# A change to a kernel

A Trainium2 kernel in Tile. Each change is traced through the code before it is run; then its result is given, and at the end why.

## The inputs

The reference program's inputs, by name, type and shape:

~~~text
x: float32 [4, 8, 512, 512]
L0_conv_Wq: float32 [512, 512]
L0_conv_bnq_g: float32 [512]
L0_conv_bnq_b: float32 [512]
L0_conv_bnq_m: float32 [512]
L0_conv_bnq_v: float32 [512]
L0_conv_Wk: float32 [512, 512]
L0_conv_bnk_g: float32 [512]
L0_conv_bnk_b: float32 [512]
L0_conv_bnk_m: float32 [512]
L0_conv_bnk_v: float32 [512]
L0_conv_Wv: float32 [512, 512]
L0_conv_bnv_g: float32 [512]
L0_conv_bnv_b: float32 [512]
L0_conv_bnv_m: float32 [512]
L0_conv_bnv_v: float32 [512]
L0_conv_Wp: float32 [512, 512]
L0_conv_bnp_g: float32 [512]
L0_conv_bnp_b: float32 [512]
L0_conv_bnp_m: float32 [512]
L0_conv_bnp_v: float32 [512]
L0_conv_bias_table: float32 [1023, 8]
L0_conv_gate_scale: float32 [512]
L0_conv_gate_shift: float32 [512]
L1_conv_w: float32 [8, 1, 13, 13]
L2_conv_weight: float32 [8, 8, 3, 3]
L2_conv_bias: float32 [8]
L3_conv_weight: float32 [8, 8, 3, 3]
L3_conv_bias: float32 [8]
~~~

## The kernel

This version passes the check below. Parts that the changes do not touch are left out, as marked.

~~~python
import math
from contextlib import ExitStack
import numpy as np
import concourse.bass as bass
import concourse.tile as tile
from concourse import bass_isa, mybir
from concourse._compat import with_exitstack
from concourse.masks import make_identity
F32 = mybir.dt.float32
BF16 = mybir.dt.bfloat16
F16 = mybir.dt.float16
F32R = mybir.dt.float32r
F8 = mybir.dt.float8e4
AF = mybir.ActivationFunctionType
ALU = mybir.AluOpType
AX = mybir.AxisListType
PSUM = bass.MemoryType.PSUM
P = 128
T, B, N, D, H = 4, 8, 512, 512, 8
DH = D // H
NC = N // P
SQ = 32
G = 4
PAIR = B // G
EPS = 1e-5
MAX_Q = 127.0
ROUND = 12582912.0
K1, R1 = 13, 6
PH, NV = 4, D // 4
W1_IN, W1_OUT = 28, 16
W1_N = N // W1_OUT
X1_R, X1_U = N + 2 * R1, (D + 2 * R1) // PH
SHIFTS = 4
# ... lines 34 to 36 left out
OCT, QUAD = 8, 4
HALF, QP = P // 2, P // 4
W2_N = N // W2_ROWS
N_PREP = W2_N // 2 + 1
N_3 = W2_N // 2 + 1
LAG = 2
RING = W2_N + 2 * LAG + 5
BN = [f"L0_conv_bn{n}_{s}" for n in "qkvp" for s in "gbmv"]
COLS = BN + ["L0_conv_gate_scale", "L0_conv_gate_shift"]
def shape_constants():
# ... lines 47 to 52 left out
    for d in range(K1):
        slide[d, np.arange(PH), W1_OUT - 1 + d, np.arange(PH)] = 1
    eye = np.zeros((P // PH, PH, SHIFTS, W1_OUT, PH), np.float32)
    for o in range(W1_OUT):
        for f in range(PH):
            eye[o + R1, (f + R1) % PH, (f + R1) // PH, o, f] = 1
    inside = (p // B != OCT - 1).astype(np.float32)[:, None]
    c128 = np.concatenate([block, same, ind, inside, eye.reshape(P, -1)], 1)
    def rows(n, first_out, slots):
        into = np.zeros((3, B, 2, n, n, B), np.float32)
        for o in range(n):
            for k in range(2):
                for i, row in enumerate(slots):
                    dy = row + k * n - (o + first_out) + 1
                    if 0 <= dy < 3:
                        into[dy, np.arange(B), k, o, i, np.arange(B)] = 1
        return into.reshape(3 * B, -1)
    c24 = np.concatenate([rows(OCT, 0, [*range(OCT - 1), -1]), rows(QUAD, 1, range(QUAD))], 1)
    return c128, slide.reshape(K1, -1), c24
@with_exitstack
def network(ctx: ExitStack, tc: tile.TileContext, i: dict, out: bass.AP):
    nc = tc.nc
    x_in = i["x"]
    x1d = [[tc.dram_tile([X1_R, PH * X1_U], F32, name=f"x1_{t}_{b}") for b in range(B)] for t in range(T)]
    x2d = [tc.dram_tile([N * B, D], F32, name=f"x2_{t}") for t in range(T)]
    const = ctx.enter_context(tc.tile_pool(name="const", bufs=1))
    small = ctx.enter_context(tc.tile_pool(name="small", bufs=2))
    block = const.tile([P, P], F32, name="block")
    nc.gpsimd.dma_start(block, i["c128"][:, :P])
    ident = const.tile([P, P], F32, name="ident")
    make_identity(nc, ident)
    n_half = PAIR * N * 2
    avg = const.tile([P, P], F32, name="avg")
    nc.vector.memset(avg, 1.0 / n_half)
    avg_quarter = const.tile([P, P], F32, name="avg_quarter")
    nc.vector.memset(avg_quarter, 0.5 / n_half)
    neg_half = const.tile([P, 4 * G], F32, name="neg_half")
    nc.vector.memset(neg_half, -0.5)
    def group_steps(stats, n_groups, n, mask, weights, psum, name, n_each=D // 2, bufs=2, then=None):
        mean, m2 = stats[:, :, :, 1], stats[:, :, :, 2]
        gs = [P, n_groups]
        buf = small.tile([P, n_groups, n], F32, tag="gbuf", name=f"gbuf_{name}")
        part_sum = small.tile(gs, F32, tag="gsum", name=f"gsum_{name}")
        m = small.tile(gs, F32, tag=f"gmean_{bufs}", name=f"gmean_{name}", bufs=bufs)
        r = small.tile(gs, F32, tag=f"grstd_{bufs}", name=f"grstd_{name}", bufs=bufs)
        masks = mask.unsqueeze(1).to_broadcast([P, n_groups, n]) if mask is not None else None
        def over_partitions(src):
            nc.vector.tensor_reduce(part_sum, src, AX.X, ALU.add)
            yield
            ps = psum.tile(gs, F32, tag="misc", name=f"gps_{name}")
            nc.tensor.matmul(ps, lhsT=weights, rhs=part_sum, start=True, stop=True)
            yield
            return ps
        if mask is None:
            nc.vector.tensor_copy(m, (yield from over_partitions(mean)))
        else:
            nc.vector.tensor_mul(buf, mean, masks)
            nc.vector.tensor_copy(m, (yield from over_partitions(buf)))
        if then is not None:
            then(m)
        nc.vector.tensor_sub(buf, mean, m.unsqueeze(2).to_broadcast([P, n_groups, n]))
        nc.vector.tensor_mul(buf, buf, buf)
        nc.vector.scalar_tensor_tensor(
            buf, m2, 1.0 / n_each, buf, op0=ALU.mult, op1=ALU.add
        )
        if mask is not None:
            nc.vector.tensor_mul(buf, buf, masks)
        nc.vector.tensor_scalar_add(r, (yield from over_partitions(buf)), EPS)
        nc.gpsimd.tensor_tensor(r, r, neg_half[:, :n_groups], op=ALU.pow)
        return m, r
    def group_stats(*args, **kwargs):
        steps = group_steps(*args, **kwargs)
        while True:
            try:
                next(steps)
            except StopIteration as end:
                return end.value
    r1 = const.tile([P, G, T], F32, name="r1")
    mr1 = const.tile([P, G, T], F32, name="mr1")
    band1d = tc.dram_tile([K1_P, W1_OUT * B * SHIFTS * PH], F32, name="band1d")
    w_sum = const.tile([P, B], F32, name="w_sum")
    def norm1(g, psum):
        m, r = group_stats(
            st1[g].rearrange("p t b c k (h z) -> p t (b c k h) z", z=3), T, PAIR * NC * 4, None,
            avg_quarter, psum, f"x1_{g}", n_each=D // 4,
        )
        nc.vector.tensor_copy(r1[:, g, :], r)
        nc.vector.tensor_mul(mr1[:, g, :], m, r)
    first = ctx.enter_context(ExitStack())
    shared = first.enter_context(tc.tile_pool(name="shared", bufs=1))
    st1 = [shared.tile([P, T, PAIR, NC, 2, 6], F32, name=f"st1_{g}") for g in range(2)] * 2
    with ExitStack() as s:
        head = layer0(
            s, tc, i, x_in, x1d, ident, block, avg, group_stats, st1, norm1, band1d, r1, w_sum, shared
        )
    def pool(name, bufs=1, **where):
        return tc.tile_pool(name=name, bufs=bufs, reuse_waits="tile", **where)
    late = ctx.enter_context(pool("late", side="right"))
    c_late = late.tile([P, P + G + 1], F32, name="c_late")
    nc.gpsimd.dma_start(c_late, i["c128"][:, P : 2 * P + G + 1])
    avg_same, ind, inside = c_late[:, :P], c_late[:, P : P + G], c_late[:, P + G :]
    nc.vector.tensor_scalar_mul(avg_same, avg_same, 1.0 / n_half)
    m2 = late.tile([P, T, G], F32, name="m2")
    r2 = late.tile([P, T, G], F32, name="r2")
    most = late.tile([P, G], F32, name="most")
    early = {
        "x": ctx.enter_context(pool("x2", 7, side="right")),
        "y": ctx.enter_context(pool("y2", 2, side="right")),
        "o": ctx.enter_context(pool("o3", 6, side="right")),
    }
    with ExitStack() as s:
        ps_1 = s.enter_context(pool("ps_2", space=PSUM))
        st2 = s.enter_context(pool("st2")).tile(
            [P, T, B, W1_N // 2 // N_PS1, 6], F32, name="st2"
        )
        layer1 = Layer1(
            s, tc, x1d, x2d, avg, group_steps, r1, mr1, st2, m2, r2, most, w_sum, head, ps_1, pool
        )
        layer1.group(0)
# ... lines 172 to 187 left out
):
    nc = tc.nc
    half_scale = 0.5 / math.sqrt(D)
    ps_mm = s.enter_context(tc.tile_pool(name="ps_mm", bufs=7, space=PSUM))
    ps_1 = s.enter_context(tc.tile_pool(name="ps_1", bufs=1, space=PSUM))
    wpool = s.enter_context(tc.tile_pool(name="w0", bufs=1))
    n_x1 = W1_N * X1_U
    wv = shared.tile([P, NC * D], F32, tag="v", name="w_v")
    wkq = shared.tile([P, max(2 * NC * D, n_x1)], F32, tag="kq", name="w_kq")
# ... lines 197 to 200 left out
    eye = shared.tile([K1_P, SHIFTS, M1], F32, name="eye")
    c_twice = {n: wpool.tile([P, D], F32, name=f"c2_{n}") for n in "vkp"}
    toep = [wpool.tile([P, H, 3, N // 2 + P], BF16, name=f"toep_{j}") for j in range(3)]
    wpT = [wpool.tile([P, NC, D], F32R, name=f"wp_{j}") for j in range(2)]
    cols = wpool.tile([P, len(COLS), NC], F32, name="cols")
    a_half = wpool.tile([P, 4, NC], F32, name="a_half")
    c_half = wpool.tile([P, 4, NC], F32, name="c_half")
    xp = s.enter_context(tc.tile_pool(name="x0", bufs=4))
    xqp = s.enter_context(tc.tile_pool(name="xq0", bufs=1))
    small0 = s.enter_context(tc.tile_pool(name="s0", bufs=4))
    x1p = s.enter_context(tc.tile_pool(name="x1p", bufs=2))
    state = s.enter_context(tc.tile_pool(name="state", bufs=1))
    work = s.enter_context(tc.tile_pool(name="work", bufs=1))
    def load_weights(n, engine):
        rows = i[f"wT_{n}"].rearrange("(q c a) e -> q a c e", c=NC, a=SQ)
        for q in range(P // SQ):
            engine.dma_start(wT[n][q * SQ : (q + 1) * SQ], rows[q])
    nc.scalar.dma_start(cols.rearrange("p a b -> p (a b)"), i["cols"])
    bn = cols[:, :16, :].rearrange("p (n s) c -> p n s c", s=4)
    def batch_norms():
        neg_half = wpool.tile([P, 4, NC], F32, name="nh0")
# ... lines 222 to 234 left out
    def as_rows_of(cols, rows):
        n = cols.shape[1]
        ps = ps_mm.tile([n, P], F32, tag="mm", name="ps_rows")
        nc.tensor.transpose(ps, cols, ident)
        nc.scalar.copy(rows[:n], ps)
        return rows[:n]
    def rows_of():
        return work.tile([P, 2, P], F32, tag="kvb", name="rows", bufs=2)
    def along_free(rows, j):
        n = rows.shape[0]
        ps = ps_mm.tile([P, D], F32, tag="mm", name="ps_free")
        for c in range(NC):
            at = NC * j + c
            nc.tensor.matmul(
                ps[:, c * P : (c + 1) * P], lhsT=ident[:n, at : at + 1].to_broadcast([n, P]),
                rhs=rows, start=True, stop=True,
            )
        return ps
    def phases(x):
        return x.rearrange("p (v g) -> p g v", g=PH)
    def prepare_in(n):
        j = "qkvp".index(n)
        scale = along_free(a_rows, j)
        for k in range(NC):
            nc.vector.tensor_mul(wT[n][:, k, :], wT[n][:, k, :], scale)
        return nc.scalar.mul(c_twice[n], along_free(c_rows, j), 2.0).ins
    n_h, n_u = N - 1, toep[0].shape[3]
    def split_bias():
        parts = tc.dram_tile([3, H * 3 * n_h], BF16, name="bias_parts")
        src = state.tile([3 * H, 2, n_h], F32, tag="h_o", name="bias_table")
        own, same = src[:, 0, :], src[:, 1, :]
        nc.vector.memset(same, 0.0)
        def rows(first):
            return bass.AP(i["table"].tensor, first * N // 2, [[2 * N - 1, H], [1, n_h]])
        for x, first in enumerate((1, 2, 0)):
            cut = slice(x * H, (x + 1) * H)
            nc.scalar.dma_start(own[cut], rows(first))
            if x > 0:
                nc.scalar.dma_start(same[cut], rows(1))
        nc.vector.tensor_sub(own, own, same)
        nc.vector.tensor_scalar_mul(own, own, math.sqrt(D))
        part = state.tile([3 * H, 3, n_h], BF16, tag="h_p", name="bias_part")
        for z in range(3):
            nc.vector.tensor_copy(part[:, z, :], own)
            if z < 2:
                nc.vector.tensor_sub(own, own, part[:, z, :])
        for x in range(3):
            nc.scalar.dma_start(
                bass.AP(
                    parts.tensor, parts.offset + x * n_h,
                    [[3 * n_h, H], [H * 3 * n_h, 3], [1, n_h]],
                ),
                part[x * H : (x + 1) * H],
            )
        return parts
    def prepare_bias(parts):
        for h in range(0, H, 2):
            for z in range(3):
                hankel = state.tile(
                    [P, 6, n_u], BF16, tag="h_o" if (h + z) % 2 else "h_p", name="hankel"
                )
                nc.scalar.dma_start(
                    hankel,
                    bass.AP(
                        parts.tensor, parts.offset + (z * H + h) * 3 * n_h,
                        [[1, P], [n_h, 6], [1, n_u]],
                    ),
                )
                nc.scalar.copy(
                    toep[z][:, h : h + 2].rearrange("p h x u -> p (h x) u"), hankel[:, :, ::-1]
                )
    def prepare_out():
        gate_scale, gate_shift = cols[:, 16, :], cols[:, 17, :]
        scale_wp = work.tile([P, 2, D], F32, tag="so8", name="scale_wp")
        scale, wp = scale_wp[:, 0, :], scale_wp[:, 1, :]
        nc.scalar.copy(scale, along_free(a_rows, 3))
        shift = ps_1.tile([P, NC], F32, tag="misc", name="shift")
        for k in range(NC):
            wp32 = work.tile([P, D], F32, tag="so", name="wp32", bufs=2)
            nc.scalar.dma_start(wp32, i["wT_p"][k * P : (k + 1) * P, :])
            for e in range(NC):
                nc.tensor.matmul(
                    shift[:, e : e + 1],
                    lhsT=wp32[:, e * P : (e + 1) * P],
                    rhs=gate_shift[:, k : k + 1],
                    start=k == 0 and e == 0,
                    stop=k == NC - 1,
                    skip_group_check=True,
                )
            nc.vector.scalar_tensor_tensor(
                wp.rearrange("p (g v) -> p g v", g=PH), phases(wp32),
                gate_scale[:, k : k + 1], phases(scale), op0=ALU.mult, op1=ALU.mult,
            )
            nc.scalar.copy(wpT[0][:, k, :], wp)
            nc.vector.tensor_sub(wp, wp, wpT[0][:, k, :].bitcast(F32))
            nc.scalar.copy(wpT[1][:, k, :], wp)
        c = c_half[:, 3, :]
        nc.vector.tensor_sub(c, shift, bn[:, 3, 2, :])
        nc.vector.tensor_mul(c, c, a_half[:, 3, :])
        nc.vector.scalar_tensor_tensor(c, bn[:, 3, 1, :], 0.5, c, op0=ALU.mult, op1=ALU.add)
        rows = rows_of()[:, 0]
        nc.scalar.mul(
            c_twice["p"].rearrange("p (g v) -> p g v", g=PH),
            phases(along_free(as_rows_of(c, rows), 0)), 2.0,
        )
    def load_x(b, t, name):
        got = []
        for c in range(NC):
            xt = xp.tile([P, D], F32, tag="x", name=f"{name}_{b}_{t}_{c}")
            nc.sync.dma_start(xt, x_in[t, b, c * P : (c + 1) * P, :])
            got.append(xt)
        return got
    def load_quarters(b, t):
        xt = xqp.tile([P, N // SQ, P], F32, tag="xq", name=f"xq_{b}_{t}")
        rows = x_in[t, b].rearrange("(j s) (q f) -> q s j f", s=SQ, f=P)
        for q in range(P // SQ):
            nc.sync.dma_start(xt[q * SQ : (q + 1) * SQ], rows[q])
        return xt
    def as_rows(xt):
        flat = xt.rearrange("p j f -> p (j f)")
        return [flat[:, c * D : (c + 1) * D] for c in range(NC)]
    def count(xt, stats, pair):
        for c in range(NC):
            nc.vector.bn_stats(stats[:, pair, c, :], xt[c])
    def norm_of(g, t, stats):
        return group_stats(
            stats.rearrange("p b c (h z) -> p (b c h) z", z=3).unsqueeze(1), 1, PAIR * NC * 2,
            None, avg, ps_1, f"x0_{g}_{t}", bufs=2 * T + 1,
        )
    def new_stats(g, t):
        return small0.tile([P, PAIR, NC, 6], F32, tag="st0", name=f"st0_{g}_{t}")
    def neuron_o(ps, j, t, spikes):
        scale, most = half_scale * 2**t, float(2**t)
        h = h_of["o"][:, j, :]
        v = work.tile([P, N], F32, tag="v", name="v_o", bufs=2)
        if t == 0:
            nc.scalar.mul(v, ps, scale)
        else:
            nc.vector.scalar_tensor_tensor(v, ps, scale, h, op0=ALU.mult, op1=ALU.add)
        nc.vector.tensor_scalar(spikes, v, most, None, op0=ALU.is_ge, saturate=False)
        if t < T - 1:
            nc.vector.scalar_tensor_tensor(h, v, most, v, op0=ALU.is_lt, op1=ALU.mult)
    def neuron_q(ps, c, t, spikes):
        a_col, c_col = a_half[:, 0, c : c + 1], c_half[:, 0, c : c + 1]
        h = h_of["q"][:, c, :]
        v = work.tile([P, N], F32, tag="v", name="v_q", bufs=2)
        if t == 0:
            nc.vector.tensor_scalar(v, ps, a_col, c_col, op0=ALU.mult, op1=ALU.add)
        else:
            nc.vector.scalar_tensor_tensor(v, ps, a_col, h, op0=ALU.mult, op1=ALU.add)
        nc.vector.tensor_scalar(spikes, v, 1.0, None, op0=ALU.is_ge, saturate=False)
        if t < T - 1:
            nc.vector.scalar_tensor_tensor(v, v, 1.0, v, op0=ALU.is_lt, op1=ALU.mult)
            nc.scalar.activation(h, v, AF.Identity, bias=c_col, scale=0.5)
    def potential(ps, n, c, t):
        before = c_twice[n] if t == 0 else h_of[n][:, c, :]
        v = work.tile([P, D], F32, tag="v", name=f"v_{n}", bufs=2)
        op = nc.vector.scalar_tensor_tensor(v, before, 0.5, ps, op0=ALU.mult, op1=ALU.add)
        potentials.append(op.ins)
        return v
    def keep(v, n, c, t):
        if t < T - 1:
            h = h_of[n][:, c, :]
            nc.vector.scalar_tensor_tensor(h, v, 1.0, v, op0=ALU.is_lt, op1=ALU.mult)
            nc.gpsimd.tensor_add(h, h, c_twice[n])
    def transposed(xt, k):
        xk = work.tile([P, N], F32, tag="xn", name="xn", bufs=5)
        nc.vector.transpose(
            xk.rearrange("p (j s) -> p j s", s=SQ), xt[:, :, k * SQ : (k + 1) * SQ]
        )
        return xk
    def new_spikes():
        return {
            "q": work.tile([P, NC, 2, N], F8, tag="q", name="q"),
            "v": work.tile([P, NC, H, 2, DH], F8, tag="vtok", name="vtok"),
            "both": work.tile([P, 2, H, 2, DH], F8, tag="both", name="both"),
            "kvb": [],
        }
    def project_in(n, c, xn, got, t):
        ps = ps_mm.tile([P, D], F32, tag="mm", name="ps_in")
        cut = slice(c * P, (c + 1) * P)
        for k in range(NC):
            lhsT, rhs = (wT["q"][:, k, cut], xn[k]) if n == "q" else (xn[k][:, cut], wT[n][:, k, :])
            mm = nc.tensor.matmul(ps, lhsT=lhsT, rhs=rhs, start=k == 0, stop=k == NC - 1)
        if n == "q":
            neuron_q(ps, c, t, got["q"][:, c, t % 2, :])
        else:
            v = potential(ps, n, c, t)
            out, own = got["k"][:, c, :], v
            if n == "v":
                out, own = got["v"][:, c, :, t % 2, :], v.rearrange("p (h e) -> p h e", e=DH)
            nc.vector.tensor_scalar(out, own, 1.0, None, op0=ALU.is_ge, saturate=False)
            keep(v, n, c, t)
        return mm.ins
    def keys_values(got, t):
        k, v, two = got["k"], got["v"], t % 2
        nc.vector.tensor_tensor(
            got["both"][:, :, :, two, :], v[:, :2, :, two, :], v[:, 2:, :, two, :], op=ALU.add,
            saturate=False,
        )
        kv = ps_mm.tile([P, NC, P], F32, tag="mm", name="ps_kv")
        for j in range(NC):
            for c in range(NC):
                nc.tensor.matmul(
                    kv[:, j, :], lhsT=k[:, c, j * P : (j + 1) * P],
                    rhs=v[:, c, 2 * j : 2 * j + 2, two, :],
                    start=j == 0 and c == 0, stop=c == NC - 1, skip_group_check=True,
                )
        kvb = work.tile([P, NC, P], F16, tag="kvb", name="kvb", bufs=2)
        nc.vector.tensor_mul(kvb, kv, block.unsqueeze(1).to_broadcast([P, NC, P]))
        got["kvb"].append(kvb)
    def attend(got, t):
        q, v, both = got["q"], *(
            got[n].rearrange("p c h t e -> p c h (t e)") for n in ("v", "both")
        )
        spikes = work.tile([P, NC, 2, N], F8, tag="so8", name="so8")
        half = N // 2
        common, own = {}, {}
        def biased(out, src, h, x, start):
            for c in range(2):
                u = P * (1 - c)
                for z in range(3):
                    nc.tensor.matmul(
                        out, lhsT=src[:, c, h, :], rhs=toep[z][:, h, x, u : u + half],
                        start=start and c == 0 and z == 0, stop=c == 1 and z == 2,
                        skip_group_check=True,
                    )
        def shared_part(j):
            common[j] = ps_mm.tile([P, 2, half], F32, tag="mm", name="ps_x")
            for two in range(2):
                biased(common[j][:, two, :], both, 2 * j + two, 0, two == 0)
        def own_part(h):
            own[h] = ps = ps_mm.tile([P, 2, half], F32, tag="mm", name="ps_own")
            nc.scalar.copy(
                ps, common[h // 2][:, h % 2, :].unsqueeze(1).to_broadcast([P, 2, half])
            )
            biased(ps[:, 0, :], v[:, 2:], h, 1, False)
            biased(ps[:, 1, :], v[:, :2], h, 2, False)
        def finish(j):
            ps = [ps_mm.tile([P, N], F32, tag="mm", name=f"ps_f{a}") for a in range(2)]
            for two in range(2):
                rows = own[2 * j + two].rearrange("p a n -> p (a n)")
                for a in range(2):
                    nc.scalar.copy(
                        ps[a][two * DH : (two + 1) * DH, :], rows[a * DH : (a + 1) * DH, :]
                    )
            for a in range(2):
                nc.tensor.matmul(
                    ps[a], lhsT=got["kvb"][a][:, j, :], rhs=q[:, j, a, :], start=False, stop=True,
                    skip_group_check=True,
                )
                neuron_o(ps[a], j, t + a, spikes[:, j, a, :])
        shared_part(0)
        own_part(0)
        for j in range(NC):
            if j + 1 < NC:
                shared_part(j + 1)
            own_part(2 * j + 1)
            if j + 1 < NC:
                own_part(2 * j + 2)
            finish(j)
        return spikes
    def project_out(so, c, xt, b, t):
        dst = x1d[t][b]
        last = D + 2 * R1 - 1
        ps = ps_mm.tile([P, D], F32, tag="mm", name="ps_out")
        tokens = work.tile([P, NC, P], F32R, tag="so", name="so", bufs=2)
        nc.scalar.copy(tokens, so[:, :, t % 2, c * P : (c + 1) * P])
        for k in range(NC):
            for z in range(2):
                nc.tensor.matmul(
                    ps, lhsT=tokens[:, k, :], rhs=wpT[z][:, k, :],
                    start=k == 0 and z == 0, stop=k == NC - 1 and z == 1,
                )
        v = potential(ps, "p", c, t)
        x1 = x1p.tile([P, PH, X1_U], F32, tag="x1", name=f"x1s_{b}_{t}_{c}")
        by_phase = xt.rearrange("p (v g) -> p g v", g=PH)
        for z in range(2):
            f, u = (2 * z + R1) % PH, (2 * z + R1) // PH
            own = x1[:, f : f + 2, u : u + NV]
            two = slice(2 * z, 2 * z + 2)
            nc.vector.scalar_tensor_tensor(
                own, v.rearrange("p (g v) -> p g v", g=PH)[:, two, :], 1.0,
                by_phase[:, two, :], op0=ALU.is_ge, op1=ALU.add,
            )
            nc.vector.bn_stats(st1[b // PAIR][:, t, b % PAIR, c, z, :], own)
        keep(v, "p", c, t)
        for f in range(PH):
            right = D + R1 + (f - R1 - D) % PH
            for first, end, mirror in ((f, R1, 2 * R1), (right, last + 1, 2 * (last - R1))):
                n = len(range(first, end, PH))
                u, fm, um = first // PH, (mirror - first) % PH, (mirror - first) // PH
                nc.gpsimd.tensor_copy(
                    x1[:, f, u : u + n], x1[:, fm, um - n + 1 : um + 1][:, ::-1]
                )
        flat = x1.rearrange("p f u -> p (f u)")
        at = R1 + c * P
        nc.gpsimd.dma_start(dst[at : at + P, :], flat)
        for n in range(R1):
            if c == 0:
                nc.scalar.dma_start(dst[n : n + 1, :], flat[R1 - n : R1 - n + 1, :])
            if c == NC - 1:
                row = P - 1 - R1 + n
                nc.scalar.dma_start(dst[X1_R - 1 - n : X1_R - n, :], flat[row : row + 1, :])
    steps = [(b, t) for b in range(B) for t in range(T)]
    last = len(steps) - 1
    norms, xs, xns = {}, {}, {}
    potentials = []
    def statistics(g, t, pair, xt):
        key = g, t
        if pair == 0:
            norms[key] = new_stats(g, t)
        count(xt, norms[key], pair)
        if pair == PAIR - 1:
            norms[key] = norm_of(g, t, norms[key])
    def transpose(n, k):
        if n <= last:
            b, t = steps[n]
            if k == 0:
                m, r = norms[b // PAIR, t]
                flat = xs[n].rearrange("p j f -> p (j f)")
                nc.vector.tensor_scalar(flat, flat, m, r, op0=ALU.subtract, op1=ALU.mult)
            xns.setdefault(n, []).append(transposed(xs[n], k))
            if k == NC - 1:
                del xs[n]
    def load(n):
        if n <= last:
            xs[n] = load_quarters(*steps[n])
    def next_group(n):
        g, j = divmod(n + 1, PAIR * T)
        if g + 1 < G:
            t, pair = divmod(j, PAIR)
            statistics(g + 1, t, pair, load_x((g + 1) * PAIR + pair, t, "xs"))
    def start_layer1():
        band = shared.tile([K1_P, W1_OUT, B, SHIFTS, PH], F32, tag="v", name="band1")
        nc.sync.dma_start(band.rearrange("p r c s o -> p (r c s o)"), band1d)
        x = shared.tile([K1_P, W1_N, X1_U], F32, tag="kq", name="x1_0_0")
        load_image(nc, x, x1d[0][0])
        bt = shared.tile([K1_P, SHIFTS, M1], F32, name="bt_0_0")
        image_bands(nc, bt, band, 0, r1[:, 0, 0:1], eye)
        return band, eye, x, bt
    normed = batch_norms()
    rows = rows_of()
    a_rows = as_rows_of(a_half.rearrange("p n c -> p (n c)"), rows[:, 0])
    c_rows = as_rows_of(c_half[:, :3, :].rearrange("p n c -> p (n c)"), rows[:, 1])
    with tc.issue_after(normed):
        load(0)
        statistics(0, 0, 0, as_rows(xs[0]))
        statistics(0, 0, 1, load_x(1, 0, "xs"))
        for n in "vkq":
            load_weights(n, nc.sync)
        bias_parts = split_bias()
    for k in range(NC):
        transpose(0, k)
    prepare_in("v")
    first = []
    h_of = {n: state.tile([P, NC, N], F32, tag=f"h_{n}", name=f"h_{n}") for n in "vkq"}
    for n in range(last + 3):
        done = n - 2
        if done >= 0:
            b, t = steps[done]
            if done % 2 == 0:
                with tc.issue_after(did) if done == 0 else ExitStack():
                    so = attend(spikes, t)
            residual = load_x(b, t, "xr")
            if done == last - 1:
                head = start_layer1()
        if n <= last:
            if n % 2 == 0:
                spikes = new_spikes()
            spikes["k"] = work.tile([P, NC, D], F8, tag="k", name="k")
            g, j = divmod(n, PAIR * T)
            if n > 0:
                load(n + 1)
            if j == 2 and g > 0:
                norm1(g - 1, ps_1)
            if g == 0 and 0 < n < T - 1:
                statistics(0, n + 1, 0, as_rows(xs[n + 1]))
                statistics(0, n + 1, 1, load_x(1, n + 1, "xs"))
            if n > 0:
                next_group(n - 1)
        for a, name in enumerate("vkq"):
            for c in range(NC):
                if n <= last:
                    did = project_in(name, c, xns[n], spikes, steps[n][1])
                if (n, name, c) == (0, "v", 0):
                    first += [prepare_in("k"), did, potentials[0]]
                    with ExitStack() as behind:
                        for op in first:
                            behind.enter_context(tc.issue_after(op))
                        load(1)
                        statistics(0, 1, 0, as_rows(xs[1]))
                        statistics(0, 1, 1, load_x(1, 1, "xs"))
                if done >= 0 and a < 2 and c % 2:
                    project_out(so, 2 * a + c // 2, residual[2 * a + c // 2], b, t)
                if a == 2 and c % 2:
                    transpose(n + 1, c // 2)
            if name == "k" and n <= last:
                keys_values(spikes, steps[n][1])
        if n <= last:
            del xns[n]
        for k in range(2, NC):
            transpose(n + 1, k)
        if n == 0:
            with ExitStack() as behind:
                for op in first:
                    behind.enter_context(tc.issue_after(op))
                prepare_bias(bias_parts)
                prepare_out()
                next_group(-1)
                bands1(tc, i, band1d, w_sum, eye, ps_mm, state)
            for name in "op":
                h_of[name] = state.tile([P, NC, N], F32, tag=f"h_{name}", name=f"h_{name}")
    return head
def bands1(tc, i, band1d, w_sum, eye, psum, state):
    nc = tc.nc
    n_s = SHIFTS * PH
    n_w, n_p = K1 + 2 * (PH - 1), K1 * PH
    scratch = state.tile([P, 2 * P + B * n_w + PH * n_p + B], F32, tag="h_p", name="bands1")
    at = 0
    def part(n_part, n):
        nonlocal at
        at += n
        return scratch[:n_part, at - n : at]
    zeros, band = part(K1_P, P), part(n_p, P)
    w1 = part(K1, B * n_w).rearrange("k (c d) -> k c d", c=B)
    c13 = part(K1, PH * n_p).rearrange("k (f j) -> k f j", f=PH)
    rows = part(K1, B)
    nc.scalar.dma_start(
        c13, i["c13"].rearrange("k (f j) -> k f j", f=PH)[:, :, (W1_OUT - 1) * PH :][:, :, :n_p]
    )
    nc.vector.memset(w1, 0.0)
    taps = w1[:, :, PH - 1 : PH - 1 + K1]
    nc.scalar.dma_start(taps, i["w1"].rearrange("k (c d) -> k c d", c=B))
    nc.scalar.dma_start(
        eye.rearrange("p s m -> p (s m)"), i["c128"][:K1_P, i["c128"].shape[1] - SHIFTS * M1 :]
    )
    nc.vector.memset(zeros, 0.0)
    rest = band1d.rearrange("p (r m) -> p r m", r=W1_OUT)
    nc.scalar.dma_start(rest, zeros.unsqueeze(1).to_broadcast([K1_P, W1_OUT, P]))
    ps = psum.tile([n_p, P], F32, tag="mm", name="ps_band")
    for f in range(PH):
        nc.tensor.matmul(
            ps, lhsT=c13[:, f, :], rhs=w1[:, :, f : f + n_s], start=f == 0, stop=f == PH - 1
        )
    nc.vector.tensor_copy(
        band.rearrange("p (m o) -> p m o", o=PH), ps.rearrange("p (m o) -> p m o", o=PH)[:, :, ::-1]
    )
    row = W1_OUT * P
    nc.scalar.dma_start(
        bass.AP(band1d.tensor, band1d.offset, [[row, n_p], [PH * row + P, W1_OUT], [1, P]]),
        band.unsqueeze(1).to_broadcast([n_p, W1_OUT, P]),
    )
    nc.vector.tensor_reduce(rows, w1, AX.X, ALU.add)
    nc.vector.memset(zeros[:K1, :], 1.0)
    ps = psum.tile([P, B], F32, tag="mm", name="ps_sum")
    nc.tensor.matmul(ps, lhsT=zeros[:K1, :], rhs=rows, start=True, stop=True)
    nc.vector.tensor_copy(w_sum, ps)
def load_image(nc, xt, src):
    row, n_half = PH * X1_U, W1_N // 2
    for w0 in (0, n_half):
        nc.sync.dma_start(
            xt[:, w0 : w0 + n_half, :],
            bass.AP(
                src.tensor, src.offset + w0 * W1_OUT * row,
                [[X1_U, K1_P], [W1_OUT * row, n_half], [1, X1_U]],
            ),
        )
def image_bands(nc, bt, band, b, r, eye):
    for z in range(SHIFTS):
        split = [x.rearrange("p (r o) -> p r o", o=PH) for x in (bt[:, z, :], eye[:, z, :])]
        nc.vector.scalar_tensor_tensor(
            split[0], band[:, :, b, z, :], r[:K1_P], split[1], op0=ALU.mult, op1=ALU.add
        )
class Layer1:
# ... lines 710 to 723 left out
    def image(self, g, b, t, off):
        nc = self.nc
        n_half = W1_N // 2
# ... lines 727 to 729 left out
        else:
            xt = self.xp.tile([K1_P, W1_N, X1_U], F32, tag="x", name=f"x1_{b}_{t}")
            load_image(nc, xt, self.x1d[t][b])
            bt = self.bp.tile([K1_P, SHIFTS, M1], F32, tag="bt", name=f"bt_{b}_{t}")
            image_bands(nc, bt, self.band, b, self.r1[:, g, t : t + 1], self.eye)
        xo = self.op.tile([P, n_half // N_PS1, N_PS1 * NV], F32, tag="xo", name=f"xo1_{b}_{t}")
        for a in range(n_half // N_PS1):
            ps = self.ps_c.tile([P, N_PS1 * NV], F32, tag="conv", name="ps_conv1")
# ... lines 738 to 758 left out
        dst = self.x2d[t]
# ... lines 760 to 769 left out
    def group(self, g):
        nc = self.nc
        n_a = W1_N // 2 // N_PS1
        self.ends[g] = [
            self.bp.tile([P, T, PAIR, n_a], F32, tag=name, name=f"{name}_{g}") for name in ("hi", "lo")
        ]
        for b in range(g * PAIR, (g + 1) * PAIR):
            off = self.bp.tile([P, T], F32, tag="off", name=f"off_{b}")
# ... lines 778 to 787 left out
        steps = self.group_steps(
            self.st2[:, :, g * PAIR : (g + 1) * PAIR].rearrange(
                "p t b k (h z) -> p t (b k h) z", z=3
            ),
            T, PAIR * n_a * 2, None, self.avg, self.ps_1, f"x2_{g}",
        )
# ... lines 794 to 811 left out
def weights23(tc, i, pool, early, ps_1, ident, inside):
    nc = tc.nc
    def col(name, n=1):
        return pool.tile([P, n], F32, name=name)
# ... lines 816 to 818 left out
    into = early["x"].tile([P, 2, D], F32, tag="x", name="into2")
    into2 = into.rearrange("p n d -> p (n d)")[:n_taps, :n2]
    nc.scalar.dma_start(into2, i["c24"][:, :n2])
    parts = early["y"].tile([P, 2, D], F32, tag="y", name="parts")
# ... lines 823 to 833 left out
    def banded(into, taps, n, band, name):
        size, n_c = n * B, taps.shape[1]
        for k in range(2):
            ps = ps_1.tile([P, n, n_c], F32, tag="misc", name=f"ps_{name}")
# ... lines 838 to 849 left out
    band3 = pool.tile([P, 2, 4, QP], F32, name="band3")
    banded(into3, w3, QUAD, band3, "band3")
    w["band3"] = band3[:, :, :3, :]
    w["sum3"] = pool.tile([P, 2, QP], F32, name="sum3")
# ... lines 854 to 856 left out
    wall = early["y"].tile([P, 2, D], F32, tag="y", name="wall")
# ... lines 858 to 866 left out
    w["band2"] = band2 = pool.tile([P, 3, 3, HALF], BF16, name="band2")
    banded(into2, w2, OCT, band2, "band2")
    nc.vector.tensor_scalar_mul(band2[:, 2], band2[:, 0], inside)
    w["xq"] = [pool.tile([P, 2, PH + 2, NV], BF16, name=f"xq_{j}") for j in range(3)]
    for xq in w["xq"]:
        nc.gpsimd.memset(xq, 0.0)
    w["st3"] = [pool.tile([P, W2_N, 6], F32, name=f"st3_{j}") for j in range(2)]
    w["sums"] = [pool.tile([P, 2, W2_N], F32, name=f"sums_{j}") for j in range(2)]
# ... lines 875 to 880 left out
):
# ... lines 882 to 886 left out
    one = wpool.tile([P, 1], F32, name="most_1")
    nc.vector.tensor_reduce(one, most, AX.X, ALU.max)
    ps = ps_1.tile([1, P], F32, tag="misc", name="ps_most")
    nc.tensor.transpose(ps, one, ident)
    top = wpool.tile([1, 1], F32, name="top")
# ... lines 892 to 894 left out
    ones = wpool.tile([1, P], F32, name="ones_1")
    nc.vector.memset(ones, 1.0)
    ps = ps_1.tile([P, 1], F32, tag="misc", name="ps_top")
    nc.tensor.matmul(ps, lhsT=ones, rhs=top, start=True, stop=True)
    sx = wpool.tile([P, 1], F32, name="sx")
# ... lines 900 to 902 left out
    for mine, src in ((w["m"], m2), (w["r"], r2)):
        own = wpool.tile([P, T, G], F32, tag="own", name="own")
# ... lines 905 to 910 left out
    x3 = s.enter_context(pool("x3")).tile([P, RING, PH + 2, NV], F32, name="x3")
    free, slots, edged = list(range(RING)), {}, set()
    ahead, ready = {}, {}
    def rows_of(t, row, n, n_p):
        src = x2d[t]
        return bass.AP(
            src.tensor, src.offset + row * B * D, [[D, n_p], [W2_ROWS * B * D, n], [1, D]]
        )
    def load(t, p):
        ahead[t, p] = xt = early["x"].tile([P, 2, D], F32, tag="x", name=f"x2_{t}_{p}")
        first = 2 * p * W2_ROWS
# ... lines 922 to 936 left out
    def part_of(p):
        return (slice(QP, HALF), slice(0, 1)) if p == N_PREP - 1 else (slice(0, P), slice(0, 2))
    def tiles_apart(t, p):
        tiles = part_of(p)[1]
        return [slice(j, j + 1) for j in range(2)] if (t, p) == (0, 0) else [tiles]
    def normalise(t, p):
        own = part_of(p)[0]
        x = ahead.pop((t, p))
        y = early["y"].tile([P, 2, D], F32, tag="y", name="y2")
# ... lines 946 to 974 left out
    def per(t):
        return 4 if t == 0 else 2
    def token(weights, at):
        ps = ps_1.tile([P, 1], F32, tag="misc", name="token")
        own = weights[at:, :]
        nc.tensor.matmul(
            ps[: P - at, :], lhsT=own, rhs=own[:, :1], start=True, stop=True,
            tile_position=(at, 0),
        )
    def products2(ps, t, k, dx, last):
        halves = [slice(a * HALF, (a + 1) * HALF) for a in range(2)]
        for a, half in enumerate(halves):
# ... lines 987 to 999 left out
    def layer2(t, p):
        for k in (2 * p, 2 * p + 1) if p < N_PREP - 1 else (W2_N,):
            if k < W2_N:
                open2[k] = ps_2.tile([P, D], F32, tag="conv2", name="ps_conv2")
# ... lines 1004 to 1017 left out
    def evict2(t, k, ps):
# ... lines 1019 to 1029 left out
        if summed:
            square = wpool.tile([P, D], BF16, tag="square", name="square")
# ... lines 1032 to 1039 left out
    def norm3(t):
# ... lines 1041 to 1045 left out
        stats = st3.rearrange("p (a n) z -> p a n z", n=n)[:, :, 1:, :]
# ... lines 1047 to 1058 left out
        zero = wpool.tile([P, 1], F32, tag="zero", name="zero")
        pad = wpool.tile([P, PH + 2, NV], F32, tag="pad", name="pad")
        band = wpool.tile([P, 2, 3, QP], F32, tag="band", name="band_t")
        const = wpool.tile([P, 1], F32, tag="const", name="const")
        def padding(m):
            nc.vector.tensor_sub(zero, m, w["b2"])
            nc.gpsimd.tensor_copy(
                pad.rearrange("p g v -> p (g v)"), zero.to_broadcast([P, (PH + 2) * NV])
            )
        norms[t] = zero, band, const, pad
# ... lines 1069 to 1073 left out
        scaled = wpool.tile([P, 1], F32, tag="scaled", name="scaled")
# ... lines 1075 to 1077 left out
        ps = ps_1.tile([P, 1], F32, tag="misc", name="ps_const")
# ... lines 1079 to 1087 left out
    def banks3(i):
        got, first_low = [], QUAD * (N_3 - 2) + 2
        if i < N_3 - 1:
            first = QUAD * (i - 1) + 2
            got.append([(q, c) for c, q in enumerate(range(first, first + QUAD)) if q >= -1])
        k = N_3 - 2 + i
        got.append([(QUAD * k + c, c) for c in range(QUAD) if QUAD * k + c >= first_low])
        return got
    def quad_of(t, q):
        k, g = divmod(q, QUAD)
        if 0 <= k < W2_N:
            return x3[g * QP : (g + 1) * QP, slots[t, k]], g
        return norms[t][3][g * QP : (g + 1) * QP], g
    def edge(t, i):
        zero = norms[t][0]
        for quads in banks3(i):
            for q, _ in quads:
                for k in (q // QUAD, (q + 1) // QUAD):
                    if 0 <= k < W2_N and (t, k) not in edged:
                        edged.add((t, k))
                        flat = x3[:, slots[t, k]].rearrange("p g v -> p (g v)")
                        n = (PH + 2) * NV
                        nc.gpsimd.tensor_copy(flat[:, 0 : n : n - 1], zero.to_broadcast([P, 2]))
    def products3(banks, n, dx, last):
        t, i = divmod(n, N_3)
        band = norms[t][1]
# ... lines 1114 to 1125 left out
    def layer3(n):
        t, i = divmod(n, N_3)
        if n < T * N_3:
# ... lines 1129 to 1131 left out
            open3[n] = [
                space.tile([P, D], F32, tag=tag, name=f"ps_{tag}") for _ in banks3(i)
# ... lines 1134 to 1144 left out
    def evict3(t, i, banks):
        const = norms[t][2]
        for ps, quads in zip(banks, banks3(i)):
            o = early["o"].tile([P, D], F32, tag="o", name="o3")
# ... lines 1149 to 1168 left out
        free.extend(slots.pop((t, k)) for k in done_with)
    n_all = T * N_PREP
    norms, norm = {}, iter(())
# ... lines 1172 to 1193 left out
def kernel(**inputs):
# ... lines 1195 to 1199 left out
    arrays = {
# ... lines 1201 to 1207 left out
        "b2": np.tile(a["L2_conv_bias"], W2_ROWS)[:, None],
        "b3": np.tile(a["L3_conv_bias"], W2_ROWS)[:, None],
# ... lines 1210 to 1215 left out
    aps = {
        k: nc.dram_tensor(f"in_{k}", v.shape, F32, kind="ExternalInput").ap()
        for k, v in arrays.items()
    }
    out = nc.dram_tensor("out_0", (T, B, N, D), F32, kind="ExternalOutput").ap()
    with tile.TileContext(nc) as tc:
        network(tc, aps, out)
    got = run_bass_kernel_spmd(nc, [{f"in_{k}": v for k, v in arrays.items()}], core_ids=[0])
    return got.results[0]["out_0"]
~~~

## The check

Each version is built for the chip and then run in the instruction-level simulator with its race detector on. The run must end, and the outputs must be finite and agree with the reference within bounds. A version can fail by a data race, a semaphore race, a deadlock, NaN or inf, wrong values, a read of memory that it has not written, or a refusal by the build. The simulator fills memory that was never written with NaN and refuses most reads of bytes that still belong to an earlier tile. Tile gives a tile its slot at its first write; tiles of one tag take their slots in the order in which the code first writes them, while other ready work may be reordered; a deadlock over slots is found when the kernel is built. The race detector takes semaphore waits and drains, with what follows from them, as order. Queue order serves between TensorE's matmuls and transposes, except in the row-tile case below; on another engine it does not order a compute instruction's write after an earlier compute instruction's read, whatever the distance. It also counts as data races, when nothing orders them, two engines on one PSUM bank and 32-partition quadrant, reads included; two matmuls from different row tiles of one tiling mode into one bank and quadrant; and two Pool instructions in which different Q7 cores both read or both write the same 16 partitions, the cores being counted from each operand's start partition. A wait on an engine's compute instruction covers its earlier compute instructions. Most reads of SBUF or PSUM bytes last written under another tensor's name are refused, padding included.

## Change 1, to the kernel above

~~~diff
--- before.py
+++ after.py
@@ -84,20 +84,22 @@
     n_half = PAIR * N * 2
     avg = const.tile([P, P], F32, name="avg")
     nc.vector.memset(avg, 1.0 / n_half)
-    avg_quarter = const.tile([P, P], F32, name="avg_quarter")
-    nc.vector.memset(avg_quarter, 0.5 / n_half)
     neg_half = const.tile([P, 4 * G], F32, name="neg_half")
     nc.vector.memset(neg_half, -0.5)
-    def group_steps(stats, n_groups, n, mask, weights, psum, name, n_each=D // 2, bufs=2, then=None):
+    def group_steps(
+        stats, n_groups, n, mask, weights, psum, name, n_each=D // 2, bufs=2, then=None, share=None
+    ):
         mean, m2 = stats[:, :, :, 1], stats[:, :, :, 2]
         gs = [P, n_groups]
-        buf = small.tile([P, n_groups, n], F32, tag="gbuf", name=f"gbuf_{name}")
+        buf = small.tile([P, n_groups, n], F32, tag="gbuf", name=f"gbuf_{name}", bufs=1)
         part_sum = small.tile(gs, F32, tag="gsum", name=f"gsum_{name}")
         m = small.tile(gs, F32, tag=f"gmean_{bufs}", name=f"gmean_{name}", bufs=bufs)
         r = small.tile(gs, F32, tag=f"grstd_{bufs}", name=f"grstd_{name}", bufs=bufs)
         masks = mask.unsqueeze(1).to_broadcast([P, n_groups, n]) if mask is not None else None
         def over_partitions(src):
             nc.vector.tensor_reduce(part_sum, src, AX.X, ALU.add)
+            if share is not None:
+                nc.vector.tensor_scalar_mul(part_sum, part_sum, share)
             yield
             ps = psum.tile(gs, F32, tag="misc", name=f"gps_{name}")
             nc.tensor.matmul(ps, lhsT=weights, rhs=part_sum, start=True, stop=True)
@@ -134,7 +136,7 @@
     def norm1(g, psum):
         m, r = group_stats(
             st1[g].rearrange("p t b c k (h z) -> p t (b c k h) z", z=3), T, PAIR * NC * 4, None,
-            avg_quarter, psum, f"x1_{g}", n_each=D // 4,
+            avg, psum, f"x1_{g}", n_each=D // 4, share=0.5,
         )
         nc.vector.tensor_copy(r1[:, g, :], r)
         nc.vector.tensor_mul(mr1[:, g, :], m, r)
@@ -303,15 +305,22 @@
                 nc.scalar.copy(
                     toep[z][:, h : h + 2].rearrange("p h x u -> p (h x) u"), hankel[:, :, ::-1]
                 )
-    def prepare_out():
+    def load_out(pool, tag, first, n):
+        rows = []
+        for k in range(first, first + n):
+            rows.append(pool.tile([P, D], F32, tag=tag, name=f"wp32_{k}"))
+            nc.scalar.dma_start(rows[-1], i["wT_p"][k * P : (k + 1) * P, :])
+        return rows
+    def prepare_out(wp_rows):
         gate_scale, gate_shift = cols[:, 16, :], cols[:, 17, :]
         scale_wp = work.tile([P, 2, D], F32, tag="so8", name="scale_wp")
         scale, wp = scale_wp[:, 0, :], scale_wp[:, 1, :]
         nc.scalar.copy(scale, along_free(a_rows, 3))
         shift = ps_1.tile([P, NC], F32, tag="misc", name="shift")
         for k in range(NC):
-            wp32 = work.tile([P, D], F32, tag="so", name="wp32", bufs=2)
-            nc.scalar.dma_start(wp32, i["wT_p"][k * P : (k + 1) * P, :])
+            if k == NC - 1:
+                wp_rows += load_out(x1p, "x1", k, 1)
+            wp32 = wp_rows[k]
             for e in range(NC):
                 nc.tensor.matmul(
                     shift[:, e : e + 1],
@@ -382,7 +391,7 @@
             nc.vector.tensor_scalar(v, ps, a_col, c_col, op0=ALU.mult, op1=ALU.add)
         else:
             nc.vector.scalar_tensor_tensor(v, ps, a_col, h, op0=ALU.mult, op1=ALU.add)
-        nc.vector.tensor_scalar(spikes, v, 1.0, None, op0=ALU.is_ge, saturate=False)
+        nc.vector.tensor_scalar(spikes, v, 1.0, None, op0=ALU.is_ge)
         if t < T - 1:
             nc.vector.scalar_tensor_tensor(v, v, 1.0, v, op0=ALU.is_lt, op1=ALU.mult)
             nc.scalar.activation(h, v, AF.Identity, bias=c_col, scale=0.5)
@@ -405,7 +414,7 @@
         return xk
     def new_spikes():
         return {
-            "q": work.tile([P, NC, 2, N], F8, tag="q", name="q"),
+            "q": work.tile([P, NC, 2, N], F16, tag="q", name="q"),
             "v": work.tile([P, NC, H, 2, DH], F8, tag="vtok", name="vtok"),
             "both": work.tile([P, 2, H, 2, DH], F8, tag="both", name="both"),
             "kvb": [],
@@ -426,12 +435,14 @@
             nc.vector.tensor_scalar(out, own, 1.0, None, op0=ALU.is_ge, saturate=False)
             keep(v, n, c, t)
         return mm.ins
-    def keys_values(got, t):
-        k, v, two = got["k"], got["v"], t % 2
+    def add_halves(got, t):
+        v, two = got["v"], t % 2
         nc.vector.tensor_tensor(
             got["both"][:, :, :, two, :], v[:, :2, :, two, :], v[:, 2:, :, two, :], op=ALU.add,
             saturate=False,
         )
+    def keys_values(got, t):
+        k, v, two = got["k"], got["v"], t % 2
         kv = ps_mm.tile([P, NC, P], F32, tag="mm", name="ps_kv")
         for j in range(NC):
             for c in range(NC):
@@ -485,6 +496,7 @@
                 )
                 neuron_o(ps[a], j, t + a, spikes[:, j, a, :])
         shared_part(0)
+        keys_values(got, t + 1)
         own_part(0)
         for j in range(NC):
             if j + 1 < NC:
@@ -498,7 +510,8 @@
         dst = x1d[t][b]
         last = D + 2 * R1 - 1
         ps = ps_mm.tile([P, D], F32, tag="mm", name="ps_out")
-        tokens = work.tile([P, NC, P], F32R, tag="so", name="so", bufs=2)
+        tag, n_bufs = ("xn", 5) if b == B - 1 and t >= T - 2 else ("so", 1)
+        tokens = work.tile([P, NC, P], F32R, tag=tag, name="so", bufs=n_bufs)
         nc.scalar.copy(tokens, so[:, :, t % 2, c * P : (c + 1) * P])
         for k in range(NC):
             for z in range(2):
@@ -530,23 +543,27 @@
         flat = x1.rearrange("p f u -> p (f u)")
         at = R1 + c * P
         nc.gpsimd.dma_start(dst[at : at + P, :], flat)
-        for n in range(R1):
-            if c == 0:
-                nc.scalar.dma_start(dst[n : n + 1, :], flat[R1 - n : R1 - n + 1, :])
-            if c == NC - 1:
-                row = P - 1 - R1 + n
-                nc.scalar.dma_start(dst[X1_R - 1 - n : X1_R - n, :], flat[row : row + 1, :])
+        row = PH * X1_U
+        if c == 0:
+            mirror = bass.AP(dst.tensor, dst.offset + (R1 - 1) * row, [[-row, R1], [1, row]])
+            nc.gpsimd.dma_start(mirror, flat[1 : R1 + 1, :])
+        if c == NC - 1:
+            mirror = bass.AP(dst.tensor, dst.offset + (X1_R - 1) * row, [[-row, R1], [1, row]])
+            nc.gpsimd.dma_start(mirror, flat[P - 1 - R1 : P - 1, :])
     steps = [(b, t) for b in range(B) for t in range(T)]
     last = len(steps) - 1
-    norms, xs, xns = {}, {}, {}
+    norms, xs, xns, due = {}, {}, {}, []
     potentials = []
-    def statistics(g, t, pair, xt):
+    def statistics(g, t, pair, xt, later=False):
         key = g, t
         if pair == 0:
             norms[key] = new_stats(g, t)
         count(xt, norms[key], pair)
         if pair == PAIR - 1:
-            norms[key] = norm_of(g, t, norms[key])
+            if later:
+                due.append(key)
+            else:
+                norms[key] = norm_of(g, t, norms[key])
     def transpose(n, k):
         if n <= last:
             b, t = steps[n]
@@ -564,7 +581,7 @@
         g, j = divmod(n + 1, PAIR * T)
         if g + 1 < G:
             t, pair = divmod(j, PAIR)
-            statistics(g + 1, t, pair, load_x((g + 1) * PAIR + pair, t, "xs"))
+            statistics(g + 1, t, pair, load_x((g + 1) * PAIR + pair, t, "xs"), later=True)
     def start_layer1():
         band = shared.tile([K1_P, W1_OUT, B, SHIFTS, PH], F32, tag="v", name="band1")
         nc.sync.dma_start(band.rearrange("p r c s o -> p (r c s o)"), band1d)
@@ -583,7 +600,6 @@
         statistics(0, 0, 1, load_x(1, 0, "xs"))
         for n in "vkq":
             load_weights(n, nc.sync)
-        bias_parts = split_bias()
     for k in range(NC):
         transpose(0, k)
     prepare_in("v")
@@ -611,6 +627,9 @@
             if g == 0 and 0 < n < T - 1:
                 statistics(0, n + 1, 0, as_rows(xs[n + 1]))
                 statistics(0, n + 1, 1, load_x(1, n + 1, "xs"))
+            while due:
+                g, t_due = due.pop()
+                norms[g, t_due] = norm_of(g, t_due, norms[g, t_due])
             if n > 0:
                 next_group(n - 1)
         for a, name in enumerate("vkq"):
@@ -629,8 +648,10 @@
                     project_out(so, 2 * a + c // 2, residual[2 * a + c // 2], b, t)
                 if a == 2 and c % 2:
                     transpose(n + 1, c // 2)
+                if (a, c) == (2, 2) and n <= last and n % 2 == 0:
+                    keys_values(spikes, steps[n][1])
             if name == "k" and n <= last:
-                keys_values(spikes, steps[n][1])
+                add_halves(spikes, steps[n][1])
         if n <= last:
             del xns[n]
         for k in range(2, NC):
@@ -639,10 +660,12 @@
             with ExitStack() as behind:
                 for op in first:
                     behind.enter_context(tc.issue_after(op))
-                prepare_bias(bias_parts)
-                prepare_out()
+                wp_rows = load_out(x1p, "x1", 0, 2) + load_out(work, "so", 2, 1)
+                prepare_bias(split_bias())
                 next_group(-1)
-                bands1(tc, i, band1d, w_sum, eye, ps_mm, state)
+        if n == 1:
+            prepare_out(wp_rows)
+            bands1(tc, i, band1d, w_sum, eye, ps_mm, state)
             for name in "op":
                 h_of[name] = state.tile([P, NC, N], F32, tag=f"h_{name}", name=f"h_{name}")
     return head
~~~

### Trace

1. Hunks in order.
 - `avg_quarter` goes. `gbuf` drops to one buffer. `share` scales `part_sum`, and `norm1` uses `avg` with 0.5.
 - `load_out` puts rows 0 and 1 of `wT_p` in `x1p` tag "x1", row 2 in `work` tag "so", and row 3 in "x1" inside `prepare_out`.
 - `q` becomes F16. `add_halves` is split from `keys_values`. The odd step's `keys_values` moves into `attend`, after `shared_part(0)`.
 - `tokens`: "so" with 1 buffer, or "xn" for the last two steps. Mirror rows: two `gpsimd` DMAs.
 - `due` delays `norm_of`. `split_bias` moves to the end of n = 0.
 - `prepare_out`, `bands1` and the allocation of `h_o`, `h_p` move to the end of n = 1. The even step's `keys_values` moves to (a, c) = (2, 2).

2. Is the mean still the same? `avg` is 1/n_half and `part_sum` is multiplied by 0.5, so the product equals the old 0.5/n_half. The multiply comes before the `yield` and the matmul, on the tile that the matmul reads. Equal.

3. One `gbuf` slot: `buf` is first written after the first `over_partitions` and last read by the second reduce. `group_stats` drains its generator, so layer 0 never has two open. The layer 1 and 3 callers of the generator are partly left out; the printed lines show no second open one.

4. Weight rows: `wp32_0` and `wp32_1` fill both "x1" slots, `wp32_2` the one "so" slot. At k = 3 the new "x1" tile needs `wp32_0`, whose last readers were emitted at k = 0. The first `x1` and `tokens` come at n = 2, after `prepare_out`. No cycle. In "xn", tokens appear only for done = 30 and 31, after the reads of step 31's four tiles; sizes are both 2048 B.

5. Spikes: the final matmul has lhsT `kvb` F16 and rhs `q` F16, legal; 0 and 1 are exact. At n = 0 `keys_values` reads k of step 0 before n = 1 rewrites tag "k". At n = 2 `attend(spikes, t)` runs before `new_spikes`, so `got["k"]` is step 1's and `t + 1` gives two = 1. `kvb` is [even, odd], as `finish` indexes it. The last pair at n = 32 reads step 31's k likewise.

6. Tag "kvb", 2 slots: `rows` holds one and kvb(0) the other. In `prepare_out`, `along_free(a_rows, 3)` is the last reader of `rows`, then `rows_of()` takes that slot and is done with it before kvb(1) at n = 2. Closed.

7. `due`: key (1,0) is appended at n = 1 and normed at n = 2, while its first use is `transpose(8, 0)` at n = 7. (1,3) is appended at n = 7, normed at n = 8, used at n = 10. (3,3) is normed at n = 24. The loop overwrites `g`, but later lines of the trip do not read it.

8. Mirrors: element i of the top AP is row 5 − i, from flat[1 + i]; the old line had dst[n] from flat[6 − n], the same. Bottom: row 523 − i from flat[121 + i], the same. Shapes are [6, 524] on both sides.

9. Space in bytes per partition, with M1 taken as 64: shared 8192 + 16768 + 1024 + 1024 + 3072 = 30080. w0: 6144 + 55296 + 16384 + 480 = 78304. x0, xq, x1p, s0: 8192 + 8192 + 4224 + 768 = 21376. state 40960. work: kvb 2048, so8 4096, so 2048, v 4096, xn 10240, q 8192, vtok 4096, both 2048, k 2048 = 38912. const 1760, small about 1280. Total 212672, against about 212,800 (the Trainium skill's SBUF page gives about 208 KiB usable). It fits by about 150 B on the printed lines; lines 197 to 200 and 222 to 234 are left out, so the margin stays uncertain.

10. `split_bias` takes `h_o` for `src` and `h_p` for `part`, then the hankels follow in the same tag order as before. `toep` is still written before `attend` at n = 2.

11. Which written bits does `attend` need? `own_part` fills its bank with `nc.scalar.copy(ps, ...)`, then calls `biased(..., False)`, so no matmul has start. `finish` does the same with `start=False` on `ps[a]`. The Trainium skill's PSUM page says ScalarE writes do not change the bits, and a matmul without start overwrites where they are clear. So each such bank must have all 512 columns set by its previous matmul users.

12. Who leaves bits clear? In `along_free` each of four matmuls has `start=True` on 128 columns of one bank. Each start clears the whole 2 KiB bank in the written quadrants, so after c = 3 only columns 384 to 511 are set. `ps_rows` writes 128 columns in quadrant 0. `ps_band` is [52, 128]: columns 128 up are clear in quadrants 0 and 1. `ps_sum` is [P, 8]: columns 8 up are clear in all quadrants.

13. Before the change these came at the end of n = 0, and step 1's twelve `ps_in` tiles plus `ps_kv`, each 512 columns wide, passed through the seven "mm" slots before `attend`. `tc.issue_after(did)` held `attend` behind the last of those projections.

14. Now the order of "mm" tiles after step 1's projections is: ps_free, ps_rows, ps_free, ps_band, ps_sum (end of n = 1), then at n = 2 ps_x(0), ps_kv, ps_own(0), ps_x(1), ps_own(1), ps_own(2), ps_f0, ps_f1. Taking slots in rotation from s: s, s+1, s+2, s+3, s+4, s+5, s+6, and ps_own(0) falls on s again, the first ps_free bank.

15. Does a full-width matmul come between on that bank? Only ps_x(0) and ps_kv lie between, on s+5 and s+6. `did` is now older than `prepare_out`, so its edge does not help. For ps_own(0) the first matmuls of the two `biased` calls overwrite columns 0 to 383 and the copied common part is lost there. ps_own(1) gets the second ps_free bank, s+2. ps_own(2) gets ps_band's, s+3. ps_f0 gets ps_sum's, s+4, where the kv-times-q matmul overwrites the copied bias everywhere past column 8.

16. Could another slot choice save it? If freed slots are not taken in rotation, the partial tiles might sit on fewer banks. But the first pair uses common, kv, own, common, own, own, f0, f1 over seven banks, and only the two commons and kv restore bits without losing a copied part. Escape needs the partial banks to coincide with those three.

17. Effect: no error is raised and the values stay finite. For b = 0, t = 0 and 1, heads 0 to 2 lose their bias part, `neuron_o` thresholds wrong potentials, and its state feeds later t. The spikes enter `x1` and the norms.

18. Weighing: the seeded accumulation on banks whose bits were left clear is the first fault met, at n = 2, and depends only on slot choice. The thin space margin of step 9 ranks behind it. The forecast is finite but wrong outputs.

Verdict before the run: it gives wrong values (chance of passing: 24 in 100).

### Result

The version was refused by the build.

~~~text
ValueError: I-1166: neuron-cc cannot compile the DMA traced at kernel.py:549. Its destination access pattern on x1_0_0_57 is [[-524, 6], [1, 524]] ([step, count] in elements, after Bass reshaped it to match the other side), starting at element 2620. Dim 0 has a step of -524, and only a later dim may step backwards through DRAM. Issue one DMA for each step of dim 0, or copy in forward order and reorder afterwards (a matmul with a flipped identity reverses the partitions of finite values).
  line 1246, in kernel: got = run_bass_kernel_spmd(nc, [{f"in_{k}": v for k, v in arrays.items()}], core_ids=[0])
~~~

## Trying a fix

The build refuses the top mirror DMA in `project_out`. `X1_U` is (512 + 12) // 4 = 131, so `row = PH * X1_U` is 524; with `R1` = 6 the access pattern is [[-524, 6], [1, 524]] and its start (6 - 1) * 524 = 2620, as printed. Its dim 0 walks backwards through DRAM, which is not allowed. Step 8 checked which rows the elements reach and the shapes, not the sign of the step. The change set this off by folding six one-row DMAs into one. The bottom mirror has the same step and would be refused next, from element 523 * 524 = 274052. The repair must reverse the rows without a negative dim 0; flipping the SBUF side would reverse partitions instead. One DMA per row does it, as the message allows, and both mirrors can stay on the `nc.gpsimd` queue.

~~~diff
--- before.py
+++ after.py
@@ -544,11 +544,10 @@
         at = R1 + c * P
         nc.gpsimd.dma_start(dst[at : at + P, :], flat)
-        row = PH * X1_U
-        if c == 0:
-            mirror = bass.AP(dst.tensor, dst.offset + (R1 - 1) * row, [[-row, R1], [1, row]])
-            nc.gpsimd.dma_start(mirror, flat[1 : R1 + 1, :])
-        if c == NC - 1:
-            mirror = bass.AP(dst.tensor, dst.offset + (X1_R - 1) * row, [[-row, R1], [1, row]])
-            nc.gpsimd.dma_start(mirror, flat[P - 1 - R1 : P - 1, :])
+        for n in range(R1):
+            if c == 0:
+                nc.gpsimd.dma_start(dst[n : n + 1, :], flat[R1 - n : R1 - n + 1, :])
+            if c == NC - 1:
+                row = P - 1 - R1 + n
+                nc.gpsimd.dma_start(dst[X1_R - 1 - n : X1_R - n, :], flat[row : row + 1, :])
     steps = [(b, t) for b in range(B) for t in range(T)]
     last = len(steps) - 1
~~~

Each mirror DMA now names one row of 524 elements on both sides, so no printed DRAM pattern steps backwards in dim 0, and the same rows are written as in the passing kernel. Twelve small DMAs per image go to the Pool queue and take no tile space. The larger risk was hidden by the refusal: cleared written bits under the seeded banks of `attend`, from steps 11 to 15, and the margin of about 150 B. Wrong values remain more likely than a pass. Chance of passing: 30 in 100.

The patched version passed the check.

The pass confirms the cause, and the patch cures the fault for the check; the patched version was not run on a chip. It gives up the folding of each mirror into one DMA but keeps the `nc.gpsimd` queue. The message names another place to mend: a forward copy with the rows reordered by a flipped identity. The forecast's "Wrong values remain more likely than a pass" did not come true, and the space fitted.

## Why change 1 failed

The message alone gives the rule that decides the case: dim 0 of a DRAM pattern may not step backwards, only a later dim may. Before the change, each of these DMAs named a single row, as in `dst[n : n + 1, :]`. The reversal lay in the Python loop over `range(R1)`, so no pattern had a negative step.

On a chip. The build refuses this version, so no program exists and nothing reaches a chip.

The trace in hindsight. Step 8 held the fault. It tested "row 5 − i, from flat[1 + i]" and "Shapes are [6, 524] on both sides", then closed without asking whether a DMA may take a dim 0 step of `-row` in DRAM. The printed code hinted at it: the passing kernel mirrors by single-row DMAs, and `prepare_bias` loads forward and reverses in a ScalarE copy with `hankel[:, :, ::-1]`.

Steps 14 to 17 forecast wrong values from written bits. The patched version keeps all those lines and passed. Step 14 assumed that "mm" slots rotate, and step 15 named banks on that basis. Step 16 admitted another choice, yet step 18 ranked the suspicion first, and the forecast of the try repeated it. Whether the slot choice or something else spared the patched version is not shown. The bit rules in steps 11 and 12 match the PSUM page; what the pass contradicts is the forecast built on them.

Step 3 says that `buf` is first written after the first `over_partitions`. That holds only where `mask is None`: with a mask, `nc.vector.tensor_mul(buf, mean, masks)` writes it before. The layer 0 calls pass no mask, and the slip did not decide this case.

Step 9's sum, recounted from its own terms, is 212672 bytes. Space was not what the build refused.

To carry over. When a DMA takes a reversed pattern on DRAM, for instance after row DMAs are merged into one hand-built `bass.AP`, check the sign of the step in dim 0 as well as the addresses and shapes, since the build refuses a backward dim 0.
